# A change to a kernel

A Trainium2 kernel in raw Bass. Each change is traced through the code before it is run; then its result is given, and at the end why.

## The inputs

From the reference program:

~~~python
kernel_name = 'mk_sandwich_d1_jaxref_r8_15763e'
_drawn_inputs = setup_inputs
def setup_inputs(seed: int=0):
    np.random.seed(seed)
    _w = jnp.asarray
    def _L0_attn_setup():
        import jax, jax.numpy as jnp
        import numpy as np
        import math
        B, S, D = (4, 256, 128)
        H = 16
        HD = D // H
        DL = 32
        LAMBDA_DECAY = 0.01
        key = jax.random.key(seed)
        ks = jax.random.split(key, 8)
        sc = lambda fan_in: 1.0 / math.sqrt(fan_in)
        return {'x': jax.random.normal(ks[0], (B, S, D), dtype=jnp.float32), 'W_q': jax.random.normal(ks[1], (D, D), dtype=jnp.float32) * sc(D), 'W_k': jax.random.normal(ks[2], (D, D), dtype=jnp.float32) * sc(D), 'W_v': jax.random.normal(ks[3], (D, D), dtype=jnp.float32) * sc(D), 'W_o': jax.random.normal(ks[4], (D, D), dtype=jnp.float32) * sc(D), 'W_down_kv': jax.random.normal(ks[5], (D, DL), dtype=jnp.float32) * sc(D), 'W_up_k': jax.random.normal(ks[6], (DL, D), dtype=jnp.float32) * sc(DL), 'W_up_v': jax.random.normal(ks[7], (DL, D), dtype=jnp.float32) * sc(DL)}
    _L0_attn_in = _L0_attn_setup()
    def _L0_ffn_setup():
        import jax, jax.numpy as jnp
        import numpy as np
        DIM = 128
        HIDDEN = 384
        SCALE = 1.0 / 127.0
        def _dequant(w_int, dtype):
            return w_int.astype(dtype) * jnp.asarray(SCALE, dtype)
        key = jax.random.key(seed)
        k_x, k_g, k_u, k_d = jax.random.split(key, 4)
        x = jax.random.normal(k_x, (4, 256, DIM), dtype=jnp.float32)
        w_gate = jax.random.randint(k_g, (HIDDEN, DIM), -127, 128, dtype=jnp.int32)
        w_up = jax.random.randint(k_u, (HIDDEN, DIM), -127, 128, dtype=jnp.int32)
        w_down = jax.random.randint(k_d, (DIM, HIDDEN), -127, 128, dtype=jnp.int32)
        return {'x': x, 'w_gate': w_gate, 'w_up': w_up, 'w_down': w_down}
    _L0_ffn_in = _L0_ffn_setup()
    _d = {'L0_attn_x': _L0_attn_in['x'], 'L0_attn_W_q': _L0_attn_in['W_q'], 'L0_attn_W_k': _L0_attn_in['W_k'], 'L0_attn_W_v': _L0_attn_in['W_v'], 'L0_attn_W_o': _L0_attn_in['W_o'], 'L0_attn_W_down_kv': _L0_attn_in['W_down_kv'], 'L0_attn_W_up_k': _L0_attn_in['W_up_k'], 'L0_attn_W_up_v': _L0_attn_in['W_up_v'], 'L0_ffn_w_gate': _L0_ffn_in['w_gate'], 'L0_ffn_w_up': _L0_ffn_in['w_up'], 'L0_ffn_w_down': _L0_ffn_in['w_down']}
    _x0 = _d['L0_attn_x']
    _d['L0_attn_x'] = jax.random.normal(jax.random.fold_in(jax.random.key(seed), 1), (8, 512, 128), dtype=_x0.dtype)
    del _x0
    return _d
def setup_inputs(seed=0):
    import zlib
    import numpy as np
    out = dict(_drawn_inputs(seed))
    spreads = {}
    factors = {}
    for name, (base, spread) in spreads.items():
        noise = np.random.default_rng([zlib.crc32(name.encode()), seed]).standard_normal(out[name].shape)
        drawn = base * np.exp(spread * noise) if base else spread * noise
        out[name] = jnp.asarray(drawn.astype(out[name].dtype))
    for name, factor in factors.items():
        out[name] = (out[name] * factor).astype(out[name].dtype)
    return out
~~~

## The kernel

This version passes the check below.

~~~python
from contextlib import ExitStack
import concourse.bass as bass
from concourse import mybir
F32 = mybir.dt.float32
BF16 = mybir.dt.bfloat16
I32 = mybir.dt.int32
ALU = mybir.AluOpType
ACT = mybir.ActivationFunctionType
B, S, D = 8, 512, 128
H, HD, DL = 16, 8, 32
HID = 384
P = 128
T = S // P
J = HID // P
HG = 4
NG = H // HG
SLOTS = 2 * T * NG
GS = SLOTS // NG
DECAY = 0.01
SCORE_SCALE = 1.0 / float(D) ** 0.5
DEQUANT = 1.0 / 127.0
EPS = 1e-5
Q_PART = (0, 0, 0, 1, 1, 2)
K_PART = (0, 1, 2, 0, 1, 0)
ROWS = HD * len(Q_PART)
MAX_ROW = 2 * ROWS
ALL_ROWS = MAX_ROW + 3
QA, QB, KA, KB = range(4)
PRE = {1: ("xT", 0), 2: ("q", 0), 5: ("k", 0), 7: ("v", 0), 30: ("maxT", 0)}
ATT = {6: ("maxT", 1), 14: ("maxT", 2), 22: ("maxT", 3), 11: ("oT", 0), 19: ("oT", 1), 27: ("oT", 2)}
POST = {3: ("oT", 3), 4: ("aT", 0), 8: ("y", 0), 10: ("x1T", 0), 12: ("gate", 0), 13: ("up", 0),
        15: ("gate", 1), 16: ("up", 1), 17: ("gate", 2), 18: ("up", 2), 21: ("down", 0)}
MAX_TILES = (3, 3, 3, 3, 2, 2, 0, 0)
def started(n):
    return max(n, 0) if isinstance(n, int) else n
def runs(p):
    if not isinstance(p, int):
        return True, True, True
    return p + 1 < B, 0 <= p < B, p >= 1
def jobs(p):
    pre, att, post = runs(p)
    return {**(PRE if pre else {}), **(ATT if att else {}), **(POST if post else {})}
def job_number(p, slot):
    def whole(n):
        return min(n, B) if isinstance(n, int) else n
    before = len(PRE) * whole(p + 1) + len(ATT) * started(p) + len(POST) * started(p - 1)
    return before + sum(s <= slot for s in jobs(p))
def max_group(p, slot):
    return p * NG + slot // GS + 1
def has_max(p, slot):
    pre, att, _ = runs(p)
    return pre if slot // GS == NG - 1 else att
def wait(eng, sem, n):
    if isinstance(n, int) and n <= 0:
        return
    eng.wait_ge(sem, n)
def sandwich(nc, x, w_q, w_k, w_v, w_o, w_dkv, w_uk, w_uv, w_gate, w_up, w_down, out):
    with ExitStack() as ctx:
        def sb(name, shape, dt=F32):
            return ctx.enter_context(nc.sbuf_tensor(name, shape, dt))
        def psum(name, shape):
            return ctx.enter_context(nc.psum_tensor(name, shape, F32))
        def sem(name):
            return ctx.enter_context(nc.semaphore(name))
        spill = nc.dram_tensor("qk_parts", (P, 3, 4, S), BF16, kind="Internal").ap()
        score = psum("score", [P, 2, 2, S])
        rowscore = psum("rowscore", [P, 2, S])
        o_acc = psum("o_acc", [P, S])
        work = psum("work", [P, S])
        q_op = [sb(f"q_op{i}", [P, H, S], BF16) for i in range(2)]
        ka_op = [sb(f"ka_op{i}", [P, H, S], BF16) for i in range(2)]
        kb_op = [sb(f"kb_op{i}", [P, H, S], BF16) for i in range(2)]
        v_op = [sb(f"v_op{i}", [P, T, H, 32]) for i in range(2)]
        probs = sb("probs", [P, 4, 2, S])
        forms = sb("forms", [P, 4, S])
        parts = sb("parts", [P, 3, 4, S], BF16)
        qk = sb("qk", [P, 2, S])
        x_in = sb("x_in", [P, T, D])
        x_res = sb("x_res", [P, T, D])
        xn = sb("xn", [P, T, D])
        xn_t = sb("xn_t", [P, S])
        o_sb = sb("o_sb", [P, S])
        attn = sb("attn", [P, T, D])
        yn = sb("yn", [P, T, D])
        x1 = sb("x1", [P, T, D])
        x1n, x1n_t = attn, xn_t
        th = sb("th", [P, S])
        attn_t = th
        hid = sb("hid", [P, J, S])
        row_max = sb("row_max", [P, HG * T])
        max_junk = sb("max_junk", [P, 2, S], BF16)
        neg_max = sb("neg_max", [HG * T, 3, P], BF16)
        max_rest = sb("max_rest", [HG * T, P])
        den = sb("den", [P, T, HG])
        stats = [sb(f"stats{i}", [P, T, 6]) for i in range(4)]
        moments = [sb(f"moments{i}", [P, T, 2]) for i in range(4)]
        rstd = [sb(f"rstd{i}", [P, T]) for i in range(4)]
        ident = sb("ident", [P, P])
        minus_half = sb("minus_half", [P, T])
        grow = sb("grow", [P, 3, S])
        fix_row = sb("fix_row", [P, S + (T - 1) * P])
        fix_key = sb("fix_key", [P, P])
        wq_sb = sb("wq_sb", [P, D])
        wo_sb = sb("wo_sb", [P, D])
        wkv = sb("wkv", [P, 2, D])
        wd_sb = sb("wd_sb", [P, DL])
        wup = sb("wup", [DL, 2, D])
        wkv_sum_t = sb("wkv_sum_t", [P, D])
        lat_t = sb("lat_t", [DL, D])
        wkv_full = sb("wkv_full", [P, 2, D])
        w_int = xn[:, 0:J, :].bitcast(I32), x1n[:, 0:J, :].bitcast(I32), yn[:, 0:J, :].bitcast(I32)
        w_raw = forms[:, 0:3, 0:HID]
        wffn = sb("wffn", [P, 3, J, P])
        x_tiles = x.rearrange("b (t p) d -> b p t d", p=P)
        out_tiles = out.rearrange("b (t p) d -> b p t d", p=P)
        x_loaded, xres_loaded, stored = sem("x_loaded"), sem("xres_loaded"), sem("stored")
        w_loaded, spilled, operands_in, max_in = sem("w_loaded"), sem("spilled"), sem("operands_in"), sem("max_in")
        const_ready, exp_ready, grow_ready = sem("const_ready"), sem("exp_ready"), sem("grow_ready")
        dequantised, sum_ready = sem("dequantised"), sem("sum_ready")
        fold_done, fold_copied = sem("fold_done"), sem("fold_copied")
        turned, turned_copied = sem("turned"), sem("turned_copied")
        op_ones, v_zeroed, v_set = sem("op_ones"), sem("v_zeroed"), sem("v_set")
        job_done, job_read = sem("job_done"), sem("job_read")
        form_ready, part1_ready, rest1_ready = sem("form_ready"), sem("part1_ready"), sem("rest1_ready")
        part2_ready, part3_ready = sem("part2_ready"), sem("part3_ready")
        rstd_ready = [sem(f"rstd_ready_{n}") for n in ("x", "y", "x1", "f")]
        ln_step = [sem(f"ln_step_{n}") for n in ("x", "y", "x1", "f")]
        x1_ready = sem("x1_ready")
        tanh_ready, out_ready = sem("tanh_ready"), sem("out_ready")
        rowscore_ready, rowscore_used = sem("rowscore_ready"), sem("rowscore_used")
        neg1_ready, rest_ready, neg2_ready, neg3_ready = sem("neg1_ready"), sem("rest_ready"), sem("neg2_ready"), sem("neg3_ready")
        score_ready, fixed, shifted = sem("score_ready"), sem("fixed"), sem("shifted")
        exp_done, pv_done, o_copied = sem("exp_done"), sem("pv_done"), sem("o_copied")
        den_ready = sem("den_ready")
        passed = {e: sem(f"passed_{e}") for e in ("sp", "dve", "pool")}
        def wait_alone(eng, name, awaited, n):
            if isinstance(n, int):
                wait(eng, awaited, n)
            else:
                eng.wait_ge(awaited, n).then_inc(passed[name], 1)
        DMAS_IN = 4 * len(Q_PART)
        block = ctx.enter_context(nc.Block())
        def over_phases(phase):
            def engine(eng):
                phase(eng, -1, 1)
                phase(eng, 0, 0)
                with eng.Fori(0, (B - 2) // 2) as i:
                    phase(eng, i * 2 + 1, 1)
                    phase(eng, i * 2 + 2, 0)
                phase(eng, B - 1, 1)
                phase(eng, B, 0)
            return engine
        def batch_of(dram, b):
            return dram[bass.ds(b, 1)].rearrange("a p t d -> p (a t) d")
        def sync_phase(sp, p, par):
            pre, att, post = runs(p)
            j = p + 1
            nxt = 1 - par
            if post:
                wait_alone(sp, "sp", x1_ready, p - 1)
                sp.dma_start(x_res[:], batch_of(x_tiles, p - 1)).then_inc(xres_loaded, 16)
            if pre:
                wait_alone(sp, "sp", ln_step[0], 4 * j)
                sp.dma_start(x_in[:], batch_of(x_tiles, j)).then_inc(x_loaded, 16)
                wait_alone(sp, "sp", operands_in, 16 * DMAS_IN * j)
                for half in range(2):
                    wait_alone(sp, "sp", part3_ready, 2 * j + half + 1)
                    sp.dma_start(spill[:, :, 2 * half:2 * half + 2, :],
                                 parts[:, :, 2 * half:2 * half + 2, :]).then_inc(spilled, 16)
                    if half == 0:
                        wait_alone(sp, "sp", shifted, SLOTS * (j - 1))
                        wait_alone(sp, "sp", op_ones, 2)
                    wait_alone(sp, "sp", spilled, 16 * (2 * j + half + 1))
                    for s in range(len(Q_PART)):
                        for form in (QA, QB) if half == 0 else (KA, KB):
                            op = (q_op, q_op, ka_op, kb_op)[form][nxt]
                            row = HD * s + (ROWS if form in (QB, KB) else 0)
                            part = (Q_PART if half == 0 else K_PART)[s]
                            sp.dma_start(op[row:row + HD],
                                         spill[:, part, form, :].rearrange("(h d) t -> d h t", d=HD)
                                         ).then_inc(operands_in, 16)
            if post:
                wait_alone(sp, "sp", out_ready, p)
                sp.dma_start(batch_of(out_tiles, p - 1), x1[:]).then_inc(stored, 16)
        @block.sync
        def _(sp):
            for dst, src in ((wkv[:, 0, :], w_k), (wkv[:, 1, :], w_v), (wd_sb[:], w_dkv), (wup[:, 0, :], w_uk),
                             (wup[:, 1, :], w_uv), (wq_sb[:], w_q), (wo_sb[:], w_o),
                             (w_int[0], w_gate.rearrange("(j p) d -> p j d", p=P)),
                             (w_int[1], w_up.rearrange("(j p) d -> p j d", p=P)),
                             (w_int[2], w_down.rearrange("d (j p) -> d j p", p=P))):
                sp.dma_start(dst, src).then_inc(w_loaded, 16)
            over_phases(sync_phase)(sp)
            sp.wait_ge(stored, 16 * B)
            sp.wait_ge(spilled, 16 * 2 * B)
        def pe_phase(pe, p, par):
            pre, att, post = runs(p)
            j, nxt = p + 1, 1 - par
            todo = jobs(p)
            def scores(n):
                g, kt, pair = n // GS, n % GS // 2, n % 2
                if n == 0:
                    pe.wait_ge(operands_in, 16 * DMAS_IN * (p + 1))
                if n % GS == 0:
                    pe.wait_ge(max_in, 16 * 3 * (p * NG + g + 1))
                wait(pe, exp_done, SLOTS * p + n - 1)
                for i in range(2):
                    h = g * HG + 2 * pair + i
                    keys = slice(P * kt, P * kt + P)
                    bank = score[:, n % 2, i, :]
                    if kt < T - 1:
                        pe.matmul(bank[:, P * kt + P:S], ka_op[par][0:ALL_ROWS, h, keys],
                                  q_op[par][0:ALL_ROWS, h, P * kt + P:S], start=True, stop=True, skip_group_check=True)
                    if kt > 0:
                        pe.matmul(bank[:, 0:P * kt], kb_op[par][0:ALL_ROWS, h, keys],
                                  q_op[par][0:ALL_ROWS, h, 0:P * kt], start=True, stop=True, skip_group_check=True)
                    mm = pe.matmul(bank[:, keys], ka_op[par][0:MAX_ROW, h, keys], q_op[par][0:MAX_ROW, h, keys],
                                   start=True, stop=False, skip_group_check=True)
                mm.then_inc(score_ready, 1)
            def shift(n):
                g, kt, pair = n // GS, n % GS // 2, n % 2
                pe.wait_ge(fixed, SLOTS * p + n + 1)
                keys = slice(P * kt, P * kt + P)
                for i in range(2):
                    h = g * HG + 2 * pair + i
                    mm = pe.matmul(score[:, n % 2, i, keys], ka_op[par][MAX_ROW:ALL_ROWS, h, keys],
                                   q_op[par][MAX_ROW:ALL_ROWS, h, keys], start=False, stop=True, skip_group_check=True)
                mm.then_inc(shifted, 1)
            def row_scores(n):
                if not has_max(p, n):
                    return
                i0 = sum(MAX_TILES[:n % GS])
                mg = max_group(p, n)
                own = n // GS < NG - 1
                side, g = (par, n // GS + 1) if own else (nxt, 0)
                for i in range(i0, i0 + MAX_TILES[n % GS]):
                    if i == 0 and not own:
                        pe.wait_ge(operands_in, 16 * DMAS_IN * (j + 1))
                    wait(pe, rowscore_used, mg * HG * T + i - 1)
                    h, qt = g * HG + i // T, i % T
                    pe.matmul(rowscore[:, i % 2, :], q_op[side][0:MAX_ROW, h, P * qt:P * qt + P],
                              ka_op[side][0:MAX_ROW, h, :], start=True, stop=True).then_inc(rowscore_ready, 1)
            def weighted(n):
                g, kt = n // GS, n % GS // 2
                pe.wait_ge(exp_done, SLOTS * p + n + 2)
                if kt == 0:
                    wait(pe, o_copied, NG * p + g)
                for i in range(HG):
                    mm = pe.matmul(o_acc[32 * i:32 * i + 32, :], v_op[par][:, kt, g * HG + i, :],
                                   probs[:, (n + i // 2) % 4, i % 2, :], start=kt == 0, stop=kt == T - 1)
                mm.then_inc(pv_done, 1)
            def weighted_last():
                if not post:
                    return
                pe.wait_ge(exp_done, SLOTS * p)
                for i in range(HG):
                    mm = pe.matmul(o_acc[32 * i:32 * i + 32, :], v_op[nxt][:, T - 1, H - HG + i, :],
                                   probs[:, (SLOTS - 2 + i // 2) % 4, i % 2, :], start=False, stop=True)
                mm.then_inc(pv_done, 1)
            def turn(src):
                for t in range(T):
                    mm = pe.transpose(work[:, P * t:P * t + P], src(t), ident[:])
                return mm
            def job(kind, i, n):
                wait(pe, job_read, job_number(p, n) - 1)
                if kind == "xT":
                    pe.wait_ge(ln_step[0], 4 * (j + 1))
                    mm = turn(lambda t: xn[:, t, :])
                elif kind in "qk":
                    w = wq_sb[:] if kind == "q" else wkv_full[:, 0, :]
                    mm = pe.matmul(work[:], w, xn_t[:], start=True, stop=True)
                elif kind == "v":
                    for t in range(T):
                        mm = pe.matmul(work[:, P * t:P * t + P], xn_t[:, P * t:P * t + P], wkv_full[:, 1, :],
                                       start=True, stop=True)
                elif kind == "maxT":
                    pe.wait_ge(rowscore_used, HG * T * (max_group(p, n) + 1))
                    mm = pe.transpose(work[0:HG * T, 0:P], row_max[:], ident[:])
                elif kind == "oT":
                    pe.wait_ge(o_copied, NG * (p - 1 if i == 3 else p) + i + 1)
                    mm = turn(lambda t: o_sb[:, P * t:P * t + P])
                elif kind == "aT":
                    mm = turn(lambda t: attn[:, t, :])
                elif kind == "y":
                    for t in range(T):
                        mm = pe.matmul(work[:, P * t:P * t + P], attn_t[:, P * t:P * t + P], wo_sb[:],
                                       start=True, stop=True)
                elif kind == "x1T":
                    pe.wait_ge(ln_step[2], 4 * p)
                    mm = turn(lambda t: x1n[:, t, :])
                elif kind in ("gate", "up"):
                    mm = pe.matmul(work[:], wffn[:, 0 if kind == "gate" else 1, i, :], x1n_t[:], start=True, stop=True)
                else:
                    for t in range(T):
                        for k in range(J):
                            mm = pe.matmul(work[:, P * t:P * t + P], hid[:, k, P * t:P * t + P], wffn[:, 2, k, :],
                                           start=k == 0, stop=k == J - 1)
                mm.then_inc(job_done, 1)
            for n in range(SLOTS):
                if att:
                    scores(n)
                row_scores(n)
                if n in todo:
                    job(*todo[n], n)
                if att:
                    shift(n)
                if n == 0:
                    weighted_last()
                elif att and n % 2 == 0:
                    weighted(n - 2)
        @block.tensor
        def _(pe):
            pe.wait_ge(const_ready, 1)
            pe.wait_ge(sum_ready, 1)
            pe.transpose(score[:, 0, 0, 0:D], wkv[:, 0, :], ident[:]).then_inc(fold_done, 1)
            pe.wait_ge(fold_copied, 1)
            pe.matmul(score[0:DL, 0, 1, 0:D], wd_sb[:], wkv_sum_t[:], start=True, stop=True).then_inc(fold_done, 1)
            pe.wait_ge(fold_copied, 2)
            for i in range(2):
                mm = pe.matmul(score[:, 0, 0, D * i:D * i + D], lat_t[:], wup[:, i, :], start=True, stop=True)
            mm.then_inc(fold_done, 1)
            for m in range(3):
                pe.wait_ge(dequantised, m + 1)
                for k in range(J):
                    mm = pe.transpose(score[:, 1, m % 2, P * k:P * k + P] if m < 2 else o_acc[:, P * k:P * k + P],
                                      w_raw[:, m, P * k:P * k + P], ident[:])
                mm.then_inc(turned, 1)
            pe.wait_ge(fold_copied, 3)
            pe.wait_ge(turned_copied, 3)
            over_phases(pe_phase)(pe)
        def act_phase(act, p, par):
            pre, att, post = runs(p)
            j, nxt = p + 1, 1 - par
            todo = jobs(p)
            def first_part(half):
                f = slice(2 * half, 2 * half + 2)
                act.wait_ge(form_ready, 2 * j + half + 1)
                wait(act, spilled, 32 * j)
                nc.scalar.copy(parts[:, 0, f, :], forms[:, f, :]).then_inc(part1_ready, 1)
            def second_part(half):
                f = slice(2 * half, 2 * half + 2)
                act.wait_ge(rest1_ready, 2 * j + half + 1)
                nc.scalar.copy(parts[:, 1, f, :], forms[:, f, :]).then_inc(part2_ready, 1)
            for n in range(SLOTS):
                if att:
                    act.wait_ge(shifted, SLOTS * p + n + 1)
                    wait(act, pv_done, SLOTS // 2 * p + n // 2 - 1)
                    nc.scalar.activation(probs[:, n % 4], score[:, n % 2], ACT.Exp,
                                         scale=SCORE_SCALE).then_inc(exp_done, 1)
                if (post and n == 0) or (att and n and n % GS == 0):
                    act.wait_ge(pv_done, SLOTS // 2 * p + n // 2)
                    wait(act, job_done, job_number(p, n - 5) if n else job_number(p, 0))
                    nc.scalar.copy(o_sb[:], o_acc[:]).then_inc(o_copied, 1)
                if n % GS == GS - 1 and has_max(p, n):
                    own = n // GS < NG - 1
                    op, g = (q_op[par], n // GS + 1) if own else (q_op[nxt], 0)
                    act.wait_ge(neg3_ready, max_group(p, n) + 1)
                    for c in range(3):
                        act.dma_start(op[MAX_ROW + c:MAX_ROW + c + 1, g * HG:(g + 1) * HG, :]
                                      .rearrange("p h (q t) -> p (h q) t", q=T), neg_max[:, c, :]).then_inc(max_in, 16)
                if pre:
                    if n == 5:
                        first_part(0)
                    elif n == 7:
                        second_part(0)
                    elif n == 9:
                        first_part(1)
                    elif n == 12:
                        second_part(1)
                if n not in todo:
                    continue
                kind, i = todo[n]
                if kind in ("xT", "q", "k", "v", "aT", "x1T", "gate"):
                    act.wait_ge(job_done, job_number(p, n))
                if kind == "xT":
                    nc.scalar.copy(xn_t[:], work[:]).then_inc(job_read, 1)
                elif kind in ("q", "k"):
                    nc.scalar.copy(qk[:, 0 if kind == "q" else 1, :], work[:]).then_inc(job_read, 1)
                elif kind == "v":
                    wait(act, pv_done, SLOTS // 2 * (j - 1))
                    act.wait_ge(v_set, 2)
                    nc.scalar.copy(v_op[nxt][:, :, :, 0:HD],
                                   work[:].rearrange("p (t h d) -> p t h d", t=T, h=H)).then_inc(job_read, 1)
                elif kind == "aT":
                    nc.scalar.copy(attn_t[:], work[:]).then_inc(job_read, 1)
                elif kind == "x1T":
                    nc.scalar.copy(x1n_t[:], work[:]).then_inc(job_read, 1)
                elif kind == "gate":
                    nc.scalar.activation(th[:], work[:], ACT.Tanh, scale=0.5).then_inc(tanh_ready, 1)
        @block.scalar
        def _(act):
            act.wait_ge(exp_ready, 3)
            nc.scalar.activation(grow[:, 0, :], grow[:, 0, :], ACT.Exp, scale=-DECAY)
            nc.scalar.activation(grow[:, 2, :], grow[:, 2, :], ACT.Exp, scale=-DECAY)
            nc.scalar.activation(grow[:, 1, :], grow[:, 1, :], ACT.Exp, scale=DECAY)
            nc.scalar.activation(fix_row[:], fix_row[:], ACT.Exp, scale=2 * DECAY)
            nc.scalar.activation(fix_key[:], fix_key[:], ACT.Exp, scale=2 * DECAY).then_inc(grow_ready, 1)
            act.wait_ge(fold_done, 1)
            nc.scalar.copy(wkv_sum_t[:], score[:, 0, 0, 0:D]).then_inc(fold_copied, 1)
            act.wait_ge(fold_done, 2)
            nc.scalar.copy(lat_t[:], score[0:DL, 0, 1, 0:D]).then_inc(fold_copied, 1)
            act.wait_ge(fold_done, 3)
            nc.scalar.copy(wkv_full[:], score[:, 0, 0, 0:2 * D].rearrange("p (i d) -> p i d", i=2)).then_inc(fold_copied, 1)
            for m in range(3):
                act.wait_ge(turned, m + 1)
                src = score[:, 1, m, 0:HID] if m < 2 else o_acc[:, 0:HID]
                nc.scalar.copy(wffn[:, m], src.rearrange("p (j q) -> p j q", j=J)).then_inc(turned_copied, 1)
            over_phases(act_phase)(act)
        def dve_phase(dve, p, par):
            pre, att, post = runs(p)
            j = p + 1
            todo = jobs(p)
            def layer_norm(src, dst, which, b, done):
                step, st, mo, rs = ln_step[which], stats[which], moments[which], rstd[which]
                per = 4 if done is step else 3
                for t in range(T):
                    ins = nc.vector.bn_stats(st[:, t, :], src(t))
                ins.then_inc(step, 1)
                wait_alone(dve, "dve", step, per * b + 1)
                for t in range(T):
                    ins = nc.vector.bn_aggr(mo[:, t, :], st[:, t, :])
                ins.then_inc(step, 1)
                dve.wait_ge(step, per * b + 2)
                nc.vector.tensor_scalar(rs[:], mo[:, :, 1], EPS, None, ALU.add).then_inc(step, 1)
                dve.wait_ge(rstd_ready[which], b + 1)
                for t in range(T):
                    ins = nc.vector.tensor_scalar(dst[:, t, :], src(t), mo[:, t, 0:1], rs[:, t:t + 1],
                                                  ALU.subtract, ALU.mult)
                ins.then_inc(done, 1)
            def fix(n):
                kt = n % GS // 2
                dve.wait_ge(score_ready, SLOTS * p + n + 1)
                block_ = score[:, n % 2, :, P * kt:P * kt + P]
                nc.vector.tensor_tensor(block_, block_, fix_key[:, None, :].broadcast_to([P, 2, P]),
                                        ALU.mult).then_inc(fixed, 1)
            def maxima(n):
                if not has_max(p, n):
                    return
                i0, mg = sum(MAX_TILES[:n % GS]), max_group(p, n)
                for i in range(i0, i0 + MAX_TILES[n % GS]):
                    wait_alone(dve, "dve", rowscore_ready, mg * HG * T + i + 1)
                    nc.vector.tensor_tensor_reduce(out=max_junk[:, i % 2, :], in0=rowscore[:, i % 2, :], in1=fix_row[:, P * (T - 1 - i % T):P * (T - 1 - i % T) + S],
                                                   scale=1.0, scalar=-3.0e38, op0=ALU.mult, op1=ALU.max,
                                                   accum_out=row_max[:, i:i + 1]).then_inc(rowscore_used, 1)
            def heads_out(g, done_groups):
                sums = work[:].rearrange("p (t i c) -> p t i c", t=T, i=HG)
                nc.vector.reciprocal(den[:], sums[:, :, :, HD]).then_inc(den_ready, 1)
                dve.wait_ge(den_ready, done_groups + 1)
                dst = attn[:, :, g * HG * HD:(g + 1) * HG * HD].rearrange("p t (i d) -> p t i d", i=HG)
                nc.vector.tensor_tensor(dst, sums[:, :, :, 0:HD], den[:, :, :, None].broadcast_to([P, T, HG, HD]),
                                        ALU.mult).then_inc(job_read, 1)
            def tile(buf):
                return lambda t: buf[:, P * t:P * t + P]
            for n in range(SLOTS):
                if att:
                    fix(n)
                maxima(n)
                if pre and n == 0:
                    dve.wait_ge(x_loaded, 16 * (j + 1))
                    wait(dve, job_done, job_number(p, 0))
                    layer_norm(lambda t: x_in[:, t, :], xn, 0, j, ln_step[0])
                if post and n == 9:
                    dve.wait_ge(x1_ready, p)
                    layer_norm(lambda t: x1[:, t, :], x1n, 2, p - 1, ln_step[2])
                if n not in todo:
                    continue
                kind, i = todo[n]
                number = job_number(p, n)
                if kind in ("maxT", "oT", "y", "up", "down"):
                    dve.wait_ge(job_done, number)
                if kind == "maxT":
                    mg = max_group(p, n)
                    raw = work[0:HG * T, 0:P]
                    wait(dve, max_in, 48 * mg)
                    nc.vector.tensor_scalar(neg_max[:, 0, :], raw, -1.0, None, ALU.mult).then_inc(neg1_ready, 1)
                    dve.wait_ge(neg1_ready, mg + 1)
                    nc.vector.scalar_tensor_tensor(out=max_rest[:], in0=raw, scalar=-1.0, in1=neg_max[:, 0, :],
                                                   op0=ALU.mult, op1=ALU.subtract).then_inc(job_read, 1)
                elif kind == "oT":
                    heads_out(i, NG * (p - 1 if i == 3 else p) + i)
                elif kind == "y":
                    layer_norm(tile(work), yn, 1, p - 1, job_read)
                elif kind == "gate":
                    dve.wait_ge(tanh_ready, J * (p - 1) + i + 1)
                    nc.vector.scalar_tensor_tensor(out=th[:], in0=th[:], scalar=1.0, in1=work[:],
                                                   op0=ALU.add, op1=ALU.mult).then_inc(job_read, 1)
                elif kind == "up":
                    dve.wait_ge(job_read, number - 1)
                    nc.vector.tensor_tensor(hid[:, i, :], th[:], work[:], ALU.mult).then_inc(job_read, 1)
                elif kind == "down":
                    layer_norm(tile(work), yn, 3, p - 1, job_read)
        @block.vector
        def _(dve):
            dve.wait_ge(w_loaded, 16 * 10)
            nc.vector.tensor_tensor(wkv[:, 0, :], wkv[:, 0, :], wkv[:, 1, :], ALU.add).then_inc(sum_ready, 1)
            for m in range(3):
                nc.vector.tensor_scalar(w_raw[:, m, :].rearrange("p (j d) -> p j d", j=J), w_int[m], DEQUANT,
                                        0.5 if m == 2 else 1.0, ALU.mult, ALU.mult).then_inc(dequantised, 1)
            dve.wait_ge(const_ready, 3)
            nc.vector.tensor_scalar(fix_row[:], fix_row[:], 0.0, None, ALU.min).then_inc(exp_ready, 1)
            nc.vector.tensor_scalar(fix_key[:], fix_key[:], 0.0, None, ALU.min).then_inc(exp_ready, 1)
            for i in range(2):
                nc.vector.memset(ka_op[i][0:MAX_ROW].rearrange("p h t -> p (h t)").bitcast(F32), 0.0)
                nc.vector.memset(kb_op[i][0:MAX_ROW].rearrange("p h t -> p (h t)").bitcast(F32), 0.0)
                nc.vector.memset(ka_op[i][MAX_ROW:ALL_ROWS], 1.0)
                nc.vector.memset(kb_op[i][MAX_ROW:ALL_ROWS], 1.0).then_inc(op_ones, 1)
            dve.wait_ge(grow_ready, 1)
            over_phases(dve_phase)(dve)
        def pool_phase(pool, p, par):
            pre, att, post = runs(p)
            j = p + 1
            def form(half):
                f = slice(2 * half, 2 * half + 2)
                pool.wait_ge(job_read, job_number(p, 5 if half else 2))
                wait(pool, part3_ready, 2 * j)
                nc.gpsimd.tensor_tensor(forms[:, f, :], qk[:, half:half + 1, :].broadcast_to([P, 2, S]),
                                        grow[:, half and 1 or 0:(half and 1 or 0) + 2, :],
                                        ALU.mult).then_inc(form_ready, 1)
            def rest(half):
                f = slice(2 * half, 2 * half + 2)
                pool.wait_ge(part1_ready, 2 * j + half + 1)
                nc.gpsimd.tensor_tensor(forms[:, f, :], forms[:, f, :], parts[:, 0, f, :],
                                        ALU.subtract).then_inc(rest1_ready, 1)
            def third_part(half):
                f = slice(2 * half, 2 * half + 2)
                pool.wait_ge(part2_ready, 2 * j + half + 1)
                nc.gpsimd.tensor_tensor(parts[:, 2, f, :], forms[:, f, :], parts[:, 1, f, :],
                                        ALU.subtract).then_inc(part3_ready, 1)
            def inverse_root(which, b):
                pool.wait_ge(ln_step[which], (4 if which in (0, 2) else 3) * b + 3)
                nc.gpsimd.tensor_tensor(rstd[which][:], rstd[which][:], minus_half[:], ALU.pow).then_inc(rstd_ready[which], 1)
            for n in range(SLOTS):
                if pre and n == 0:
                    inverse_root(0, j)
                if pre and n == 3:
                    form(0)
                if pre and n == 5:
                    rest(0)
                if n % GS == 6 and has_max(p, n):
                    mg = max_group(p, n)
                    wait_alone(pool, "pool", job_read, job_number(p, n))
                    nc.gpsimd.tensor_copy(neg_max[:, 1, :], max_rest[:]).then_inc(neg2_ready, 1)
                    pool.wait_ge(neg2_ready, mg + 1)
                    nc.gpsimd.tensor_tensor(neg_max[:, 2, :], max_rest[:], neg_max[:, 1, :],
                                            ALU.subtract).then_inc(neg3_ready, 1)
                if pre and n == 6:
                    form(1)
                if post and n == 8:
                    inverse_root(1, p - 1)
                    pool.wait_ge(xres_loaded, 16 * p)
                    pool.wait_ge(job_read, job_number(p, 8))
                    wait(pool, stored, 16 * (p - 1))
                    nc.gpsimd.tensor_tensor(x1[:], yn[:], x_res[:], ALU.add).then_inc(x1_ready, 1)
                if post and n == 9:
                    inverse_root(2, p - 1)
                if pre and n == 10:
                    rest(1)
                if pre and n == 11:
                    third_part(0)
                if pre and n == 13:
                    third_part(1)
                if post and n == 21:
                    inverse_root(3, p - 1)
                    pool.wait_ge(job_read, job_number(p, 21))
                    nc.gpsimd.tensor_tensor(x1[:], yn[:], x1[:], ALU.add).then_inc(out_ready, 1)
        @block.gpsimd
        def _(pool):
            nc.gpsimd.memset(minus_half[:], -0.5)
            nc.gpsimd.memset(ident[:], 0.0).then_inc(v_zeroed, 1)
            pool.wait_ge(v_zeroed, 1)
            nc.gpsimd.affine_select(out=ident[:], in_=ident[:], compare_op=ALU.not_equal, fill=1.0, base=0,
                                    pattern=[[-1, P]], channel_multiplier=1).then_inc(const_ready, 1)
            nc.gpsimd.iota(fix_row[:], pattern=[[-1, S + (T - 1) * P]], base=(T - 1) * P, channel_multiplier=1,
                           allow_small_or_imprecise_dtypes=True).then_inc(const_ready, 1)
            nc.gpsimd.iota(fix_key[:], pattern=[[1, P]], base=0, channel_multiplier=-1,
                           allow_small_or_imprecise_dtypes=True).then_inc(const_ready, 1)
            nc.gpsimd.iota(grow[:], pattern=[[0, 3], [1, S]], base=-(S // 2), channel_multiplier=0,
                           allow_small_or_imprecise_dtypes=True).then_inc(exp_ready, 1)
            for i in range(2):
                nc.gpsimd.memset(v_op[i][:], 0.0).then_inc(v_zeroed, 1)
                pool.wait_ge(v_zeroed, i + 2)
                nc.gpsimd.memset(v_op[i][:, :, :, HD:HD + 1], 1.0).then_inc(v_set, 1)
            pool.wait_ge(grow_ready, 1)
            pool.wait_ge(turned, 3)
            over_phases(pool_phase)(pool)
INPUTS = ("L0_attn_x", "L0_attn_W_q", "L0_attn_W_k", "L0_attn_W_v", "L0_attn_W_o", "L0_attn_W_down_kv",
          "L0_attn_W_up_k", "L0_attn_W_up_v", "L0_ffn_w_gate", "L0_ffn_w_up", "L0_ffn_w_down")
def kernel(**inputs):
    import numpy as np
    import concourse.bacc as bacc
    from concourse.bass_utils import run_bass_kernel_spmd
    nc = bacc.Bacc("TRN2", target_bir_lowering=False, num_devices=1)
    arrays, args = {}, []
    for name in INPUTS:
        a = np.ascontiguousarray(inputs[name])
        arrays[name] = a
        args.append(nc.dram_tensor(name, a.shape, mybir.dt.from_np(a.dtype), kind="ExternalInput").ap())
    out = nc.dram_tensor("out", (B, S, D), F32, kind="ExternalOutput").ap()
    sandwich(nc, *args, out)
    result = run_bass_kernel_spmd(nc, [arrays], core_ids=[0])
    return result.results[0]["out"]
~~~

## The check

Each version is built for the chip and then run in the instruction-level simulator with its race detector on. The run must end, and the outputs must be finite and agree with the reference within bounds. A version can fail by a data race, a semaphore race, a deadlock, NaN or inf, wrong values, a read of memory that it has not written, or a refusal by the build. The simulator fills memory that was never written with NaN and refuses most reads of bytes that still belong to an earlier tile.

## Change 1, to the kernel above

~~~diff
--- before.py
+++ after.py
@@ -25,11 +25,13 @@
 ROWS = HD * len(Q_PART)
 MAX_ROW = 2 * ROWS
 ALL_ROWS = MAX_ROW + 3
+TWO_ONES = 0x3F803F80
 QA, QB, KA, KB = range(4)
-PRE = {1: ("xT", 0), 2: ("q", 0), 5: ("k", 0), 7: ("v", 0), 30: ("maxT", 0)}
-ATT = {6: ("maxT", 1), 14: ("maxT", 2), 22: ("maxT", 3), 11: ("oT", 0), 19: ("oT", 1), 27: ("oT", 2)}
-POST = {3: ("oT", 3), 4: ("aT", 0), 8: ("y", 0), 10: ("x1T", 0), 12: ("gate", 0), 13: ("up", 0),
-        15: ("gate", 1), 16: ("up", 1), 17: ("gate", 2), 18: ("up", 2), 21: ("down", 0)}
+PRE = {2: ("xT", 0), 4: ("q", 0), 7: ("k", 0), 10: ("v", 0), 30: ("maxT", 0)}
+ATT = {6: ("maxT", 1), 14: ("maxT", 2), 22: ("maxT", 3), 11: ("oT", 0), 21: ("oT", 1), 26: ("oT", 2)}
+POST = {3: ("oT", 3), 5: ("aT", 0), 8: ("y", 0), 13: ("x1T", 0), 15: ("gate", 0), 17: ("up", 0),
+        18: ("gate", 1), 20: ("up", 1), 23: ("gate", 2), 25: ("up", 2), 27: ("down", 0)}
+SLOT = {job: slot for part in (PRE, ATT, POST) for slot, job in part.items()}
 MAX_TILES = (3, 3, 3, 3, 2, 2, 0, 0)
 def started(n):
     return max(n, 0) if isinstance(n, int) else n
@@ -300,10 +302,10 @@
                 if att:
                     scores(n)
                 row_scores(n)
+                if att:
+                    shift(n)
                 if n in todo:
                     job(*todo[n], n)
-                if att:
-                    shift(n)
                 if n == 0:
                     weighted_last()
                 elif att and n % 2 == 0:
@@ -349,7 +351,7 @@
                                          scale=SCORE_SCALE).then_inc(exp_done, 1)
                 if (post and n == 0) or (att and n and n % GS == 0):
                     act.wait_ge(pv_done, SLOTS // 2 * p + n // 2)
-                    wait(act, job_done, job_number(p, n - 5) if n else job_number(p, 0))
+                    wait(act, job_done, job_number(p, SLOT["oT", n // GS - 2] if n > GS else 3 if n else 0))
                     nc.scalar.copy(o_sb[:], o_acc[:]).then_inc(o_copied, 1)
                 if n % GS == GS - 1 and has_max(p, n):
                     own = n // GS < NG - 1
@@ -359,13 +361,13 @@
                         act.dma_start(op[MAX_ROW + c:MAX_ROW + c + 1, g * HG:(g + 1) * HG, :]
                                       .rearrange("p h (q t) -> p (h q) t", q=T), neg_max[:, c, :]).then_inc(max_in, 16)
                 if pre:
-                    if n == 5:
+                    if n == 6:
                         first_part(0)
-                    elif n == 7:
+                    elif n == 9:
                         second_part(0)
-                    elif n == 9:
+                    elif n == 11:
                         first_part(1)
-                    elif n == 12:
+                    elif n == 14:
                         second_part(1)
                 if n not in todo:
                     continue
@@ -410,9 +412,9 @@
             pre, att, post = runs(p)
             j = p + 1
             todo = jobs(p)
-            def layer_norm(src, dst, which, b, done):
+            def norm_statistics(src, which, b):
                 step, st, mo, rs = ln_step[which], stats[which], moments[which], rstd[which]
-                per = 4 if done is step else 3
+                per = 4 if which in (0, 2) else 3
                 for t in range(T):
                     ins = nc.vector.bn_stats(st[:, t, :], src(t))
                 ins.then_inc(step, 1)
@@ -422,6 +424,8 @@
                 ins.then_inc(step, 1)
                 dve.wait_ge(step, per * b + 2)
                 nc.vector.tensor_scalar(rs[:], mo[:, :, 1], EPS, None, ALU.add).then_inc(step, 1)
+            def norm_apply(src, dst, which, b, done):
+                mo, rs = moments[which], rstd[which]
                 dve.wait_ge(rstd_ready[which], b + 1)
                 for t in range(T):
                     ins = nc.vector.tensor_scalar(dst[:, t, :], src(t), mo[:, t, 0:1], rs[:, t:t + 1],
@@ -454,14 +458,26 @@
             for n in range(SLOTS):
                 if att:
                     fix(n)
+                if pre and n == 1:
+                    norm_apply(lambda t: x_in[:, t, :], xn, 0, j, ln_step[0])
+                if post and n == 9:
+                    norm_apply(tile(work), yn, 1, p - 1, job_read)
+                if post and n == 12:
+                    norm_apply(lambda t: x1[:, t, :], x1n, 2, p - 1, ln_step[2])
+                if post and n == 28:
+                    norm_apply(tile(work), yn, 3, p - 1, job_read)
                 maxima(n)
                 if pre and n == 0:
                     dve.wait_ge(x_loaded, 16 * (j + 1))
                     wait(dve, job_done, job_number(p, 0))
-                    layer_norm(lambda t: x_in[:, t, :], xn, 0, j, ln_step[0])
-                if post and n == 9:
+                    norm_statistics(lambda t: x_in[:, t, :], 0, j)
+                if post and n == 11:
                     dve.wait_ge(x1_ready, p)
-                    layer_norm(lambda t: x1[:, t, :], x1n, 2, p - 1, ln_step[2])
+                    norm_statistics(lambda t: x1[:, t, :], 2, p - 1)
+                if todo.get(n - 1, ("", 0))[0] == "gate":
+                    dve.wait_ge(tanh_ready, J * (p - 1) + todo[n - 1][1] + 1)
+                    nc.vector.scalar_tensor_tensor(out=th[:], in0=th[:], scalar=1.0, in1=work[:],
+                                                   op0=ALU.add, op1=ALU.mult).then_inc(job_read, 1)
                 if n not in todo:
                     continue
                 kind, i = todo[n]
@@ -479,16 +495,12 @@
                 elif kind == "oT":
                     heads_out(i, NG * (p - 1 if i == 3 else p) + i)
                 elif kind == "y":
-                    layer_norm(tile(work), yn, 1, p - 1, job_read)
-                elif kind == "gate":
-                    dve.wait_ge(tanh_ready, J * (p - 1) + i + 1)
-                    nc.vector.scalar_tensor_tensor(out=th[:], in0=th[:], scalar=1.0, in1=work[:],
-                                                   op0=ALU.add, op1=ALU.mult).then_inc(job_read, 1)
+                    norm_statistics(tile(work), 1, p - 1)
                 elif kind == "up":
                     dve.wait_ge(job_read, number - 1)
                     nc.vector.tensor_tensor(hid[:, i, :], th[:], work[:], ALU.mult).then_inc(job_read, 1)
                 elif kind == "down":
-                    layer_norm(tile(work), yn, 3, p - 1, job_read)
+                    norm_statistics(tile(work), 3, p - 1)
         @block.vector
         def _(dve):
             dve.wait_ge(w_loaded, 16 * 10)
@@ -502,8 +514,9 @@
             for i in range(2):
                 nc.vector.memset(ka_op[i][0:MAX_ROW].rearrange("p h t -> p (h t)").bitcast(F32), 0.0)
                 nc.vector.memset(kb_op[i][0:MAX_ROW].rearrange("p h t -> p (h t)").bitcast(F32), 0.0)
-                nc.vector.memset(ka_op[i][MAX_ROW:ALL_ROWS], 1.0)
-                nc.vector.memset(kb_op[i][MAX_ROW:ALL_ROWS], 1.0).then_inc(op_ones, 1)
+                for op in (ka_op, kb_op):
+                    ins = nc.vector.memset(op[i][MAX_ROW:ALL_ROWS].rearrange("p h t -> p (h t)").bitcast(I32), TWO_ONES)
+                ins.then_inc(op_ones, 1)
             dve.wait_ge(grow_ready, 1)
             over_phases(dve_phase)(dve)
         def pool_phase(pool, p, par):
@@ -511,7 +524,7 @@
             j = p + 1
             def form(half):
                 f = slice(2 * half, 2 * half + 2)
-                pool.wait_ge(job_read, job_number(p, 5 if half else 2))
+                pool.wait_ge(job_read, job_number(p, SLOT["k" if half else "q", 0]))
                 wait(pool, part3_ready, 2 * j)
                 nc.gpsimd.tensor_tensor(forms[:, f, :], qk[:, half:half + 1, :].broadcast_to([P, 2, S]),
                                         grow[:, half and 1 or 0:(half and 1 or 0) + 2, :],
@@ -532,10 +545,8 @@
             for n in range(SLOTS):
                 if pre and n == 0:
                     inverse_root(0, j)
-                if pre and n == 3:
+                if pre and n == 5:
                     form(0)
-                if pre and n == 5:
-                    rest(0)
                 if n % GS == 6 and has_max(p, n):
                     mg = max_group(p, n)
                     wait_alone(pool, "pool", job_read, job_number(p, n))
@@ -543,25 +554,28 @@
                     pool.wait_ge(neg2_ready, mg + 1)
                     nc.gpsimd.tensor_tensor(neg_max[:, 2, :], max_rest[:], neg_max[:, 1, :],
                                             ALU.subtract).then_inc(neg3_ready, 1)
-                if pre and n == 6:
-                    form(1)
+                if pre and n == 7:
+                    rest(0)
                 if post and n == 8:
                     inverse_root(1, p - 1)
+                if post and n == 9:
                     pool.wait_ge(xres_loaded, 16 * p)
                     pool.wait_ge(job_read, job_number(p, 8))
                     wait(pool, stored, 16 * (p - 1))
                     nc.gpsimd.tensor_tensor(x1[:], yn[:], x_res[:], ALU.add).then_inc(x1_ready, 1)
-                if post and n == 9:
+                if pre and n == 9:
+                    form(1)
+                if post and n == 11:
                     inverse_root(2, p - 1)
-                if pre and n == 10:
+                if pre and n == 12:
                     rest(1)
-                if pre and n == 11:
                     third_part(0)
-                if pre and n == 13:
+                if pre and n == 15:
                     third_part(1)
-                if post and n == 21:
+                if post and n == 27:
                     inverse_root(3, p - 1)
-                    pool.wait_ge(job_read, job_number(p, 21))
+                if post and n == 28:
+                    pool.wait_ge(job_read, job_number(p, 27))
                     nc.gpsimd.tensor_tensor(x1[:], yn[:], x1[:], ALU.add).then_inc(out_ready, 1)
         @block.gpsimd
         def _(pool):
~~~

### Trace

1. Hunks in order.
 - Constants: `TWO_ONES`; new slots in `PRE`, `ATT` and `POST`; the `SLOT` map.
 - PE: `shift(n)` now precedes `job`.
 - ACT: the `job_done` wait before the `o_sb` copy goes through `SLOT`; the part copies move to n=6, 9, 11, 14.
 - DVE: `layer_norm` splits into `norm_statistics` and `norm_apply`. Applies sit at n=1 (`xn`), 9 (`yn`), 12 (`x1n`), 28 (`yn`); x1 statistics at n=11; the gate combine one slot after its job.
 - DVE prologue: the ones rows are written through an I32 view.
 - Pool: `form`, `rest`, `third_part`, the roots and the residual adds move to later slots.

2. Do two jobs share a slot? A middle phase has 2 xT, 3 oT3, 4 q, 5 aT, 6 maxT1, 7 k, 8 y, 10 v, 11 oT0, 13 x1T, 14 maxT2, 15 gate0, 17 up0, 18 gate1, 20 up1, 21 oT1, 22 maxT3, 23 gate2, 25 up2, 26 oT2, 27 down, 30 maxT0. That is 22 = 5+6+11 distinct slots, so the merged dictionary loses nothing and `job_number` counts correctly.

3. PE with `shift` first: `shift(n)` waits on `fixed`, which DVE raises first in slot n after `score_ready`. DVE may still be in slot n-1, waiting for job n-1, which PE has already issued. Job n waits only for the read of the previous job. That read sits in an earlier DVE or ACT slot: gate0 is read at DVE 16 before up0 at 17, gate1 at 19 before 20, gate2 at 24 before 25, y at 9 before v at 10, down at 28 before maxT0 at 30. No cycle appears.

4. `o_sb`: is it overwritten too soon? The n=8 copy waits for `job_number(p, 3)`, which covers oT3. At n=16, `SLOT["oT", 0]` = 11; at n=24, `SLOT["oT", 1]` = 21. At n=0, `job_number(p, 0)` equals the whole previous phase, oT2 at 26 included. On the other side oT1 waits for `o_copied` 4p+2 (copied at n=16) and oT2 for 4p+3 (n=24). Both directions are covered.

5. `ln_step` counts: statistics give three increments. The apply gives the fourth for which=0 and 2, and `job_read` for 1 and 3. `per` is 4 and 3 to match, so for b=0 the values 1, 2, 3 and then 4 meet Pool's `4*b+3` and PE's `4*(j+1)`. The reload of `x_in` waits for `4*j`, after the apply. The `xn` write at n=1 follows the n=0 wait for `job_number(p, 0)`, so the previous xT is finished.

6. `work` between the split halves: the tile is read at n=8 and 9 (y), and at 27 and 28 (down). The next PE write waits for `job_read`, which only the apply raises. The gate combine waits for `tanh_ready` before reading `work`, so ACT and DVE do not read that bank together. `up` waits for `job_read` at `number - 1`, the combine's own increment.

7. The Pool and ACT chain: form(0) at Pool 5 waits for q at slot 4. ACT 6 copies part 0, Pool 7 subtracts, ACT 9 copies part 1. Pool 9 runs the x1 add and then form(1) after k at 7; ACT 11, Pool 12, ACT 14 and Pool 15 follow. The x1 add waits for the DVE apply at 9, which needs `scores(9)` and therefore only exps already issued by ACT. ACT 11 waits for Pool 9, which does not need ACT 11. `neg3_ready` at ACT 7 and 15 comes from Pool 6 and 14, also free of a cycle. The sync queue's order is unchanged.

8. The I32 memset: rows 96 to 98 hold H*S bf16, an even count. 0x3F803F80 spans bits 7 to 29, which is 23 significant bits, exact in fp32 if the immediate passes that way. Each half is 0x3F80, bf16 1.0. `op_ones` still rises once per i, on the last memset.

9. Does any moved write land in a shared buffer? Within the phases the aliases come from two lines: `x1n, x1n_t = attn, xn_t` and `attn_t = th`.
 - `xn_t` is written by xT at 2 and read up to v at 10. x1T overwrites it at 13 and gate2 reads it last at 23. That is fine.
 - `th` holds attn_t from 5 until y at 8, then tanh from 15. That is fine too.
 - `attn` is the open one.

10. `attn` in phase p=1, where pre, att and post all hold. oT3 at slot 3 writes columns 96:128 of batch 0 and aT at 5 reads all of batch 0. At slot 11, DVE runs `heads_out(0, ...)`, whose target `attn[:, :, g * HG * HD:(g + 1) * HG * HD]` is columns 0:32 of batch 1. At n=12, DVE runs `norm_apply(lambda t: x1[:, t, :], x1n, 2, p - 1, ln_step[2])`, which writes `x1n[:, t, :]`, all 128 columns of `attn`, with normalised x1 of batch 0. Before the change that write came at n=9 and x1T at 10, ahead of oT0 at 11. Now it follows oT0.

11. Is group 0 written again before its use? oT1 at 21 writes columns 32:64, oT2 at 26 writes 64:96, and oT3 at slot 3 of the next phase writes 96:128. aT at slot 5 then transposes all of `attn`. Columns 0:32 still hold x1n of batch p-1. This repeats for p=1 to 7; batch 0 escapes because phase 0 has no post. One quarter of the heads entering W_o is replaced by values of roughly unit size from another batch. LayerNorm follows, so the error cannot shrink away. Everything stays finite.

12. Could the same place be reported as a race first? Both writes are DVE instructions in program order with `fix(12)` between them. No semaphore wait covers `heads_out`: `rstd_ready[2]` depends only on statistics issued earlier in slot 11. The Trainium skill's page on VectorE reports stale same-engine reads after writes, which one intervening DVE op removes, and describes the queue as strict FIFO. A write-after-write with an op between fits ordered behaviour, though a strict detector might object. The readers, x1T through `ln_step[2]` and aT through `job_read`, are both ordered.

13. Weighing: job counts, statistics, `work`, `o_sb` and the Pool chain hold. The overwrite of attention columns 0:32 happens on every schedule for batches 1 to 7. Wrong values are forecast, with a race report on the two DVE writes as the lesser possibility.

Verdict before the run: it gives wrong values (chance of passing: 3 in 100).

### Result

The version failed with a data race.

~~~text
RaceCondition: Single-core race (core 0)
WRITE(attn) without proper synchronization with prior op WRITE(attn) which is DVE instruction #357, but this WRITE is only synchronized with DVE instructions through #356.
Prior Instruction I-4833 : DVE TensorTensor wait:S[den_ready]>=R[DVE_tmp_4560] out=[dt.float32@attn_set:[[512, 128], [128, 4], [1, 32]]] in=[dt.float32@work_set:[[512, 128], [32, 16], [1, 8]], dt.float32@den_set:[[16, 128], [1, 16], [0, 8]]] op=AluOpType.mult  update:S[job_read]++1
Current Instruction I-4839 : DVE TensorScalarPtr wait:S[rstd_ready_x1]>=R[DVE_tmp_4550] out=[dt.float32@attn_set:[[512, 128], [1, 128]]] in=[dt.float32@x1_set:[[512, 128], [1, 128]], dt.float32@moments2_set:[[8, 128], [1, 1]], dt.float32@rstd2_set:[[4, 128], [1, 1]]] op0=AluOpType.subtract reverse0=False op1=AluOpType.mult reverse1=False apply_transpose=False is_tensor_scalar_addr=False is_scalar_tensor_tensor=False is_tensor_tensor_scan=False negate_second_output=False 
~~~

## Trying a fix

Step 10 found the overwrite and step 12 the unordered pair. Instruction #357 (I-4833) is oT0's `heads_out` multiply; I-4839 is the `x1n` apply, synchronised only through #356. Moving oT0 to free slot 16 puts x1T's read between them; slot 19 would deadlock ACT's copy.

~~~diff
--- before.py
+++ after.py
@@ -29,5 +29,5 @@
 QA, QB, KA, KB = range(4)
 PRE = {2: ("xT", 0), 4: ("q", 0), 7: ("k", 0), 10: ("v", 0), 30: ("maxT", 0)}
-ATT = {6: ("maxT", 1), 14: ("maxT", 2), 22: ("maxT", 3), 11: ("oT", 0), 21: ("oT", 1), 26: ("oT", 2)}
+ATT = {6: ("maxT", 1), 14: ("maxT", 2), 22: ("maxT", 3), 16: ("oT", 0), 21: ("oT", 1), 26: ("oT", 2)}
 POST = {3: ("oT", 3), 5: ("aT", 0), 8: ("y", 0), 13: ("x1T", 0), 15: ("gate", 0), 17: ("up", 0),
         18: ("gate", 1), 20: ("up", 1), 23: ("gate", 2), 25: ("up", 2), 27: ("down", 0)}
~~~

The apply at 12 raises `ln_step[2]`, x1T reads at 13, and oT0's `job_done` orders `heads_out` after both. The gate0 combine precedes oT0 in DVE slot 16 and releases `work`. ACT's copy at 16 now waits for a job of its own slot, but that job needs only `o_copied` from slot 8 and the combine, so no cycle appears. A further race hidden behind the first is the main risk. Chance of passing: 87 in 100.

The patched version passed the check.

The run confirms that moving oT0 to slot 16 removes the reported pair and leaves no fault that the check sees; the patched version was not run on a chip. The patch cures the fault: the `x1n` bytes are dead when `heads_out` writes group 0. The change's own moves all stay. Given up is oT0's early slot: ACT's `o_sb` copy at n=16 now waits for a job issued in the same slot.

## Why change 1 failed

The deciding rule, from the message, is that an overwrite by DVE of what DVE wrote needs a semaphore path from the earlier write or an explicit drain. The waits on `score_ready` in `fix(12)` and on `rstd_ready` do not follow the `job_read` of `heads_out`. In the passing kernel the apply came first, and DVE waited for oT0's `job_done` behind x1T.

A chip would be harmed (not run): even in strict order the apply replaces columns of `attn` before aT reads them.

The trace in hindsight. The forecast was right that the version fails and wrong about the kind of failure. Step 12 named the reported pair and wrote that "No semaphore wait covers `heads_out`", then judged that "A write-after-write with an op between fits ordered behaviour", allowing only that "a strict detector might object". That rested on the VectorE page's measurement of stale reads after writes, whereas the reported pair is two writes. Step 12 also credits that page with "strict FIFO"; the words stand on the TensorE and PSUM pages, and an in-order queue does not satisfy the detector either.

The printed code hinted at the stricter need: the Pool prologue runs `pool.wait_ge(v_zeroed, i + 2)` between two memsets that write the same bytes of `v_op`, and `layer_norm` waited on its own `ln_step` although other DVE instructions stand between each `bn_stats` and the `bn_aggr` that reads it. Step 13 then ranked wrong values as the certain fault, although the unordered pair is equally fixed by the code and is met at slot 12 of a phase, before any output can be compared.

The slot counts, the `ln_step` values and the 23-bit span in step 8 hold on recount. Step 9 is wrong that gate2 reads `xn_t` last at 23: up2 at 25 also multiplies by `x1n_t`, harmlessly, since the next write is xT in the next phase. Step 3 is wrong that a job waits only for the previous job's read: xT and x1T also wait for `ln_step`, oT for `o_copied` and maxT for `rowscore_used`. Step 1 is wrong that all the roots move to later slots: `inverse_root(0, j)` stays at n=0 and `inverse_root(1, p - 1)` at n=8. None of these slips bears on the failure, and the patched version passed with those places unchanged.

To carry over. When a write to an aliased buffer moves past another write on the same engine, check both whose bytes survive and whether a semaphore wait covers the earlier write. An intervening instruction does not satisfy this race detector, and its report comes before any comparison of values.
